# Diffusion stage: one-hot matrices moved to bf16, stalk values and edge differences carried as three bf16 parts, and the engines' schedule re-interleaved

A Trainium2 kernel in raw Bass, reviewed for correctness before it was run.

## The reference

~~~python
import numpy as np
import jax
import jax.numpy as jnp
def _softmax(x, axis=-1):
    return jax.nn.softmax(x, axis=axis)
def _gelu(x):
    return jax.nn.gelu(x, approximate=True)
def _silu(x):
    return jax.nn.silu(x)
def _sigmoid(x):
    return jax.nn.sigmoid(x)
def _layernorm(x, axis=-1, eps=1e-05):
    m = jnp.mean(x, axis=axis, keepdims=True)
    v = jnp.var(x, axis=axis, keepdims=True)
    return (x - m) / jnp.sqrt(v + eps)
def _scatter_add(tgt, idx, src, axis=0):
    return tgt.at[idx].add(src)
def _segment_sum(src, seg, n):
    return jax.ops.segment_sum(src, seg, n)
kernel_name = 'mk_gnn_resnorm_d2_gnn_r8_73ed4a'
def setup_inputs(seed: int=0):
    np.random.seed(seed)
    _w = jnp.asarray
    def _rec_inputs():
        import jax
        import jax.numpy as jnp
        _gk = jax.random.key(seed)
        x = -0.0003713 + 1 * jax.random.normal(jax.random.fold_in(_gk, 1), (12500, 256), jnp.float32)
        src = jax.random.randint(jax.random.fold_in(_gk, 2), (200000,), 0, 12500, jnp.int32)
        dst = jnp.minimum((12500 * jax.random.uniform(jax.random.fold_in(_gk, 3), (200000,)) ** 2.0).astype(jnp.int32), 99999)
        _o = jnp.argsort(dst, stable=True)
        src = src[_o]
        dst = dst[_o]
        edge_attr_18 = 0.00023367 + 0.999922 * jax.random.normal(jax.random.fold_in(_gk, 11), (200000, 18), jnp.float32)
        return (x, src, dst, edge_attr_18)
    x, src, dst, edge_attr_18 = _rec_inputs()
    def _L0_gnn_setup():
        import jax, jax.numpy as jnp
        import numpy as np
        N, E = (6250, 100000)
        DIM, H, D = (256, 16, 8)
        DH = D * H
        IN_RPE = 18
        SCALE = D ** (-0.5)
        EPS = 1e-16
        def _segment_softmax(compat, s, num_nodes):
            m = jax.ops.segment_max(compat, s, num_segments=num_nodes)
            ex = jnp.exp(compat - m[s])
            den = jax.ops.segment_sum(ex, s, num_segments=num_nodes)
            return ex / (den[s] + EPS)
        key = jax.random.key(seed)
        ks = jax.random.split(key, 10)
        x = jax.random.normal(ks[0], (N, DIM), dtype=jnp.float32)
        edge_index = jax.random.randint(ks[1], (2, E), 0, N, dtype=jnp.int64)
        edge_attr = jax.random.normal(ks[2], (E, IN_RPE), dtype=jnp.float32)
        Wqkv = jax.random.normal(ks[3], (DIM, 2 * DH + DIM), dtype=jnp.float32) * DIM ** (-0.5)
        bqkv = jnp.zeros((2 * DH + DIM,), dtype=jnp.float32)
        Wk_rpe = jax.random.normal(ks[4], (IN_RPE, DH), dtype=jnp.float32) * IN_RPE ** (-0.5)
        bk_rpe = jnp.zeros((DH,), dtype=jnp.float32)
        Wq_rpe = jax.random.normal(ks[5], (IN_RPE, DH), dtype=jnp.float32) * IN_RPE ** (-0.5)
        bq_rpe = jnp.zeros((DH,), dtype=jnp.float32)
        return {'x': x, 'edge_index': edge_index, 'edge_attr': edge_attr, 'Wqkv': Wqkv, 'bqkv': bqkv, 'Wk_rpe': Wk_rpe, 'bk_rpe': bk_rpe, 'Wq_rpe': Wq_rpe, 'bq_rpe': bq_rpe}
    _L0_gnn_all = _L0_gnn_setup()
    _L0_gnn_in = {k: v for k, v in _L0_gnn_all.items() if k in ('Wqkv', 'bqkv', 'Wk_rpe', 'bk_rpe', 'Wq_rpe', 'bq_rpe')}
    del _L0_gnn_all
    def _L1_gnn_setup():
        import jax, jax.numpy as jnp
        import numpy as np
        N_NODES = 12500
        IN_CH = 256
        OUT_CH = 256
        STALK = 4
        N_EDGES = 400000
        key = jax.random.key(seed)
        k1, k2, k3, k4, k5, k6 = jax.random.split(key, 6)
        x = jax.random.normal(k1, (N_NODES, IN_CH), dtype=jnp.float32)
        edge_index = jax.random.randint(k2, (2, N_EDGES), 0, N_NODES, dtype=jnp.int64)
        lim1 = 1.0 / np.sqrt(IN_CH)
        W_r = jax.random.uniform(k3, (IN_CH, STALK), minval=-lim1, maxval=lim1, dtype=jnp.float32)
        b_r = jax.random.uniform(k4, (STALK,), minval=-lim1, maxval=lim1, dtype=jnp.float32)
        lim2 = 1.0 / np.sqrt(STALK)
        W_o = jax.random.uniform(k5, (STALK, OUT_CH), minval=-lim2, maxval=lim2, dtype=jnp.float32)
        b_o = jax.random.uniform(k6, (OUT_CH,), minval=-lim2, maxval=lim2, dtype=jnp.float32)
        return {'x': x, 'edge_index': edge_index, 'W_r': W_r, 'b_r': b_r, 'W_o': W_o, 'b_o': b_o}
    _L1_gnn_all = _L1_gnn_setup()
    _L1_gnn_in = {k: v for k, v in _L1_gnn_all.items() if k in ('W_r', 'b_r', 'W_o', 'b_o')}
    del _L1_gnn_all
    return {'x': x, 'src': src, 'dst': dst, 'edge_attr_18': edge_attr_18, 'L0_gnn_Wqkv': _L0_gnn_in['Wqkv'], 'L0_gnn_bqkv': _L0_gnn_in['bqkv'], 'L0_gnn_Wk_rpe': _L0_gnn_in['Wk_rpe'], 'L0_gnn_bk_rpe': _L0_gnn_in['bk_rpe'], 'L0_gnn_Wq_rpe': _L0_gnn_in['Wq_rpe'], 'L0_gnn_bq_rpe': _L0_gnn_in['bq_rpe'], 'L1_gnn_W_r': _L1_gnn_in['W_r'], 'L1_gnn_b_r': _L1_gnn_in['b_r'], 'L1_gnn_W_o': _L1_gnn_in['W_o'], 'L1_gnn_b_o': _L1_gnn_in['b_o']}
def reference(x, src, dst, edge_attr_18, L0_gnn_Wqkv, L0_gnn_bqkv, L0_gnn_Wk_rpe, L0_gnn_bk_rpe, L0_gnn_Wq_rpe, L0_gnn_bq_rpe, L1_gnn_W_r, L1_gnn_b_r, L1_gnn_W_o, L1_gnn_b_o):
    import jax
    import jax.numpy as jnp
    def _L0_gnn_ref(x, edge_index, edge_attr, Wqkv, bqkv, Wk_rpe, bk_rpe, Wq_rpe, bq_rpe):
        import jax, jax.numpy as jnp
        import numpy as np
        N, E = (6250, 100000)
        DIM, H, D = (256, 16, 8)
        DH = D * H
        IN_RPE = 18
        SCALE = D ** (-0.5)
        EPS = 1e-16
        def _segment_softmax(compat, s, num_nodes):
            m = jax.ops.segment_max(compat, s, num_segments=num_nodes)
            ex = jnp.exp(compat - m[s])
            den = jax.ops.segment_sum(ex, s, num_segments=num_nodes)
            return ex / (den[s] + EPS)
        n = x.shape[0]
        e = edge_index.shape[1]
        qkv = x @ Wqkv + bqkv
        q = qkv[:, :DH].reshape(n, H, D)
        k = qkv[:, DH:2 * DH].reshape(n, H, D)
        v = qkv[:, 2 * DH:].reshape(n, H, DIM // H)
        s, t = (edge_index[0], edge_index[1])
        qe = q[s] * SCALE
        ke = k[t]
        ke = ke + (edge_attr @ Wk_rpe + bk_rpe).reshape(e, H, D)
        qe = qe + (edge_attr @ Wq_rpe + bq_rpe).reshape(e, H, D)
        compat = jnp.einsum('ehd,ehd->eh', qe, ke)
        attn = _segment_softmax(compat, s, n)
        msg = (v[t] * attn[..., None]).reshape(e, DIM)
        out = jax.ops.segment_sum(msg, s, num_segments=n)
        return out
    def _L1_gnn_ref(x, edge_index, W_r, b_r, W_o, b_o):
        import jax, jax.numpy as jnp
        import numpy as np
        N_NODES = 12500
        IN_CH = 256
        OUT_CH = 256
        STALK = 4
        N_EDGES = 400000
        x_stalk = x @ W_r + b_r
        src, dst = (edge_index[0], edge_index[1])
        diff = x_stalk[dst] - x_stalk[src]
        out = jnp.zeros_like(x_stalk)
        out = out.at[dst].add(diff)
        out = out.at[src].add(-diff)
        out = out @ W_o + b_o
        return jax.nn.gelu(out, approximate=False)
    edge_index = jnp.stack([src, dst])
    x = _layernorm(x + _L0_gnn_ref(x, edge_index, edge_attr_18, L0_gnn_Wqkv, L0_gnn_bqkv, L0_gnn_Wk_rpe, L0_gnn_bk_rpe, L0_gnn_Wq_rpe, L0_gnn_bq_rpe), axis=-1)
    x = _layernorm(x + _L1_gnn_ref(x, edge_index, L1_gnn_W_r, L1_gnn_b_r, L1_gnn_W_o, L1_gnn_b_o), axis=-1)
    return x
_drawn_inputs = setup_inputs
def setup_inputs(seed=0):
    import zlib
    import numpy as np
    out = dict(_drawn_inputs(seed))
    spreads = {'L0_gnn_bqkv': (0.0, 0.1), 'L0_gnn_bk_rpe': (0.0, 0.1), 'L0_gnn_bq_rpe': (0.0, 0.1)}
    factors = {}
    for name, (base, spread) in spreads.items():
        noise = np.random.default_rng([zlib.crc32(name.encode()), seed]).standard_normal(out[name].shape)
        drawn = base * np.exp(spread * noise) if base else spread * noise
        out[name] = jnp.asarray(drawn.astype(out[name].dtype))
    for name, factor in factors.items():
        out[name] = (out[name] * factor).astype(out[name].dtype)
    return out
~~~

## The kernel before

This version passed the check below.

Parts that the change does not touch are left out, as marked.

~~~python
import concourse.bass as bass
from concourse import mybir
from concourse.alu_op_type import AluOpType as ALU
from contextlib import ExitStack
F32 = mybir.dt.float32
BF16 = mybir.dt.bfloat16
I32 = mybir.dt.int32
ACT = mybir.ActivationFunctionType
AX = mybir.AxisListType
P = 128
N, E = 12500, 200000
DIM, H, D, RPE, STALK = 256, 16, 8, 18, 4
DH, DV = H * D, DIM // H
HV = DV + 1
NB = -(-N // P)
NLAST = N - (NB - 1) * P
SCALE = float(D) ** -0.5
SOFT_EPS, NORM_EPS = 1e-16, 1e-5
FAR = 1e30
CT = 16
FULL = E // (P * CT)
NCH = NB
LAST_T = 12
LAST_P = (E - FULL * P * CT) // LAST_T
assert FULL + 1 == NCH and LAST_P * LAST_T + FULL * P * CT == E
G = 8
GROUPS = 6 * -(-((E + (P - 1) * NB) // P) // (6 * G))
ST = G * GROUPS
TPP = -(-ST // P)
ATT = RPE + 1
LOC = (3 * ATT + 1) // 2
DST = LOC + 1
REC = DST + 1
BLANK = 56
# ... lines 35 to 48 left out
class Room:
    def __init__(self, nc, stack, stage):
        self.nc, self.stack, self.stage = nc, stack, stage
    def sb(self, name, shape, dt=F32):
        return self.stack.enter_context(self.nc.sbuf_tensor(f"{self.stage}_{name}", shape, dt))
    def ps(self, name, shape, dt=F32):
        return self.stack.enter_context(self.nc.psum_tensor(f"{self.stage}_{name}", shape, dt))
    def sem(self, name):
        return self.stack.enter_context(self.nc.semaphore(f"{self.stage}_{name}"))
# ... lines 58 to 88 left out
def project_and_count(nc, k, c, x, src, dst, Wqkv, bqkv, e, q_dram, kv_dram, rec_dram, counts):
# ... lines 90 to 120 left out
    BLANKS = ST // BLANK
# ... lines 122 to 276 left out
def sort_edges(nc, k, c, e, edge_attr, base, rec_dram):
# ... lines 278 to 317 left out
    STEPS = 12
# ... lines 319 to 494 left out
def attend(nc, k, c, Wk_rpe, bk_rpe, Wq_rpe, bq_rpe, q_dram, kv_dram, rec_dram, blocks_dram, packed, sums):
    SUM = DIM + H
# ... lines 497 to 520 left out
    ROWS = H * (G + 1)
# ... lines 522 to 582 left out
    with nc.Block() as block:
# ... lines 584 to 628 left out
        def _(act):
# ... lines 630 to 637 left out
            def one_hots(turn):
                need(act, tile_summed, G * (turn.g - 2))
                for t in range(G):
                    nc.scalar.activation(hot[:, turn.slot, t], c["row"][:, :], ACT.Abs, bias=rec[:, turn.slot, t, LOC:LOC + 1], scale=-1.0).then_inc(distance, 1)
                act.wait_ge(distance, G * (turn.g + 1))
                nc.scalar.activation(hot[:, turn.slot], hot[:, turn.slot], ACT.Relu, bias=1.0, scale=-1.0).then_inc(hot_built, 1)
            def step(turn, inside):
                g, after, then = turn.g, turn.after(1), turn.after(2)
                if inside(-1):
                    act.wait_ge(shift_done, g)
                    nc.scalar.activation(kv[:, turn.after(-1).slot, :, DH + DIM:], shifted[:, :, :], ACT.Exp).then_inc(exp_done, 1)
                if inside(1):
                    act.wait_ge(loc_turned, g + 2)
                    nc.scalar.activation(locT[:, after.slot], turn_ps[:, 0], ACT.Copy).then_inc(loc_copied, 1)
                    for z in range(2):
                        act.wait_ge(hot_turned, 2 * g + z + 3)
                        need(act, maxima_spread, g - 1)
                        nc.scalar.activation(hotT[:, after.slot, 4 * z:4 * z + 4], hotT_ps[:, :, :], ACT.Copy).then_inc(hot_copied, 1)
                        if z == 0:
                            act.wait_ge(rec_turned, g + 2)
                            need(act, pair_ready, 4 * (g + 1))
                            nc.scalar.activation(recT[:, :, :], recT_ps[0:K6, :, :], ACT.Copy).then_inc(rec_copied, 1)
                if inside(2):
                    matrices(then)
                if inside(0):
                    act.wait_ge(lasts_turned, g + 1)
                    need(act, tops_ready, g)
                    nc.scalar.activation(lastsT[:, :, 0:H], lastsT_ps.rearrange("p (t w) -> p t w", t=G), ACT.Copy).then_inc(lasts_copied, 1)
                if inside(2):
                    one_hots(then)
# ... lines 668 to 673 left out
        def _(dve):
            nc.vector.memset(sums[:, :, :], 0.0).then_inc(cleared, 1)
            nc.vector.memset(maxima_row[:, :], -FAR).then_inc(cleared, 1)
            nc.vector.memset(drop_row[:, :], -FAR).then_inc(cleared, 1)
            nc.vector.memset(new_block[:, 0:1], 0.0).then_inc(cleared, 1)
            nc.vector.memset(fresh[:, :], 1.0).then_inc(cleared, 1)
            nc.vector.memset(lastsT[:, :, H:], 1.0).then_inc(cleared, 1)
            nc.vector.tensor_copy(ident_bf[:, :], c["ident"][:, :]).then_inc(cleared, 1)
            dve.wait_ge(rpe_in, 64)
            nc.vector.tensor_copy(split[:, 0], weights[:, :]).then_inc(rpe_step, 1)
            dve.wait_ge(rpe_step, 1)
            nc.vector.tensor_tensor(left[:, :], weights[:, :], split[:, 0], ALU.subtract).then_inc(rpe_step, 1)
            dve.wait_ge(rpe_step, 2)
            nc.vector.tensor_copy(split[:, 1], left[:, :]).then_inc(rpe_step, 1)
            dve.wait_ge(rpe_step, 3)
            nc.vector.tensor_tensor(split[:, 2], left[:, :], split[:, 1], ALU.subtract).then_inc(rpe_step, 2)
            dve.wait_ge(cleared, 7)
            dve.wait_ge(blocks_in, 16)
            fours = tile_block[0:1, 0:ST].rearrange("a (w n) -> a w n", n=4)
            nc.vector.tensor_copy(packed[:, :], fours[:, :, 0]).then_inc(packing, 1)
            for n in range(1, 4):
                dve.wait_ge(packing, 2 * n - 1)
                nc.vector.tensor_scalar(lifted[:, :], fours[:, :, n], 8 * n, None, ALU.logical_shift_left).then_inc(packing, 1)
                dve.wait_ge(packing, 2 * n)
                nc.vector.tensor_tensor(packed[:, :], packed[:, :], lifted[:, :], ALU.bitwise_or).then_inc(packing, 1)
            nc.vector.tensor_tensor(new_block[:, 1:], tile_block[:, 1:ST], tile_block[:, 0:ST - 1], ALU.not_equal).then_inc(packing, 1)
            dve.wait_ge(packing, 8)
            nc.vector.tensor_scalar(new_block[:, 1:], new_block[:, 1:], -FAR, None, ALU.mult).then_inc(packing, 1)
            dve.wait_ge(packing, 9)
            def key(turn, u):
                keys = kv[:, turn.slot, 2 * u:2 * u + 2, 0:DH]
                dve.wait_ge(pair_ready, 4 * turn.g + u + 1)
                nc.vector.tensor_tensor(keys, keys, qk_ps[u % 2][:, :, DH:], ALU.add).then_inc(pair_keyed, 1)
            def ask(turn, u):
                keys = kv[:, turn.slot, 2 * u:2 * u + 2, 0:DH]
                dve.wait_ge(pair_keyed, 4 * turn.g + u + 1)
                nc.vector.tensor_tensor(keys, keys, qk_ps[u % 2][:, :, 0:DH], ALU.mult).then_inc(pair_used, 1)
            def step(turn, inside):
# ... lines 712 to 718 left out
                if inside(-1):
                    dve.wait_ge(maxima_spread, g)
                    nc.vector.tensor_tensor(shifted[:, :, :], compat[:, :, :], spread_ps, ALU.subtract).then_inc(shift_done, 1)
                if inside(0):
                    key(turn, 2)
# ... lines 724 to 726 left out
                    dve.wait_ge(pair_used, 4 * g + 4)
                    nc.vector.tensor_reduce(compat[:, :, :], kv[:, turn.slot, :, 0:DH].rearrange("p t (h d) -> p t h d", h=H), AX.X, ALU.add).then_inc(compat_ready, 1)
                if inside(0):
                    need(dve, maximum_taken, g)
                    nc.vector.tensor_scalar(drops[:, :, 1:G + 1], over(new_block[:, bass.ds(g * G, G)], H), 1.0, None, ALU.mult).then_inc(maximum_step, 1)
                    nc.vector.tensor_scalar(found[:, :, 0:1], maxima[:, :, G:G + 1], 1.0, None, ALU.mult).then_inc(maximum_step, 1)
                if inside(-1):
                    dve.wait_ge(exp_done, g)
# ... lines 735 to 738 left out
                if inside(0):
                    dve.wait_ge(loc_copied, g + 1)
                    nc.vector.tensor_tensor(fresh[:, 1:P], locT[:, turn.slot, 1:P], locT[:, turn.slot, 0:P - 1], ALU.not_equal).then_inc(scan_step, 1)
                    dve.wait_ge(scan_step, 3 * g + 1)
                    nc.vector.tensor_scalar(drop[:, :], fresh[:, 0:P], -FAR, None, ALU.mult).then_inc(scan_step, 1)
                    dve.wait_ge(scan_step, 3 * g + 2)
                    dve.wait_ge(compat_turned, g + 1)
                    nc.vector.tensor_tensor_scan(run[:, :], drop[:, :], turn_ps[:, 1], -FAR, ALU.add, ALU.max).then_inc(scan_step, 1)
                    dve.wait_ge(scan_step, 3 * g + 3)
                    nc.vector.tensor_tensor(lasts[:, :], run[:, :], fresh[:, 1:P + 1], ALU.mult).then_inc(lasts_ready, 1)
                if inside(-1):
# ... lines 750 to 757 left out
                    for t in range(G):
                        need(dve, tile_added, G * (g - 1) + t)
                        dve.wait_ge(tile_summed, G * (g - 1) + t + 1)
                        into = sums[:, bass.ds(block_of[t], 1), :].rearrange("p a n -> p (a n)")
                        nc.vector.tensor_tensor(into, into, sum_ps[t % 2][:, 0:SUM], ALU.add).then_inc(tile_added, 1)
                if inside(0):
                    dve.wait_ge(tops_ready, g + 1)
                    nc.vector.tensor_scalar(absent[:, :], tops[:, :, H], 0.5, -FAR, ALU.is_lt, ALU.mult).then_inc(maximum_step, 1)
                    dve.wait_ge(maximum_step, 5 * g + 3)
                    nc.vector.tensor_tensor(found[:, :, 1:].rearrange("p h t -> p t h"), tops[:, :, 0:H], spread(absent[:, :], H), ALU.add).then_inc(maximum_step, 1)
                    dve.wait_ge(maximum_step, 5 * g + 4)
                    nc.vector.tensor_tensor_scan(forward[:, :], drop_row[:, 0:ROWS], found_row[:, :], -FAR, ALU.add, ALU.max).then_inc(maximum_step, 1)
                    dve.wait_ge(maximum_step, 5 * g + 5)
                    nc.vector.tensor_tensor_scan(maxima_row[:, ::-1], drop_row[:, ROWS:0:-1], forward[:, ::-1], -FAR, ALU.add, ALU.max).then_inc(maximum_taken, 1)
                    dve.wait_ge(maximum_taken, g + 1)
                    nc.vector.tensor_tensor(fall[:, :], found[:, :, 0], maxima[:, :, 0], ALU.subtract).then_inc(fall_ready, 1)
            walk(dve, 0, GROUPS, GROUPS, step)
        @block.tensor
        def _(pe):
            pe.wait_ge(cleared, 7)
            pe.wait_ge(rpe_placed, 96)
            def turn_hot(turn, z):
                need(pe, hot_copied, 2 * turn.g + z)
                for t in range(4):
                    last = nc.tensor.transpose(hotT_ps[:, t], hot[:, turn.slot, 4 * z + t], c["ident"][:, :])
                last.then_inc(hot_turned, 1)
            def pair(turn, u):
                need(pe, pair_used, 4 * turn.g + u - 1)
                if u % 2 == 0:
                    pe.wait_ge(hot_copied, 2 * turn.g + u // 2 + 1)
                pe.wait_ge(q_in[u], 32 * (turn.g + 1))
                for w in range(2):
                    t = 2 * u + w
                    nc.tensor.matmul(qk_ps[u % 2][:, w, :], recT[:, t], rpe6[:, :], start=True, stop=False)
                    last = nc.tensor.matmul(qk_ps[u % 2][:, w, 0:DH], hotT[:, turn.slot, t], q[:, t], start=False, stop=True)
                last.then_inc(pair_ready, 1)
            def sum_tile(past, t):
                if t % 2 == 0:
                    pe.wait_ge(weighted, 4 * past.g + t // 2 + 1)
                need(pe, tile_added, G * past.g + t - 1)
                nc.tensor.matmul(sum_ps[t % 2][:, 0:SUM], hot[:, past.slot, t], kv[:, past.slot, t, DH:], start=True, stop=True).then_inc(tile_summed, 1)
            def step(turn, inside):
                g, past, after = turn.g, turn.after(-1), turn.after(1)
                if inside(1):
                    pe.wait_ge(loc_spread, g + 2)
                    need(pe, lasts_ready, g)
                    nc.tensor.transpose(turn_ps[:, 0], loc16[:, :, :].rearrange("p t h -> p (t h)"), c["ident"][:, :]).then_inc(loc_turned, 1)
                    pe.wait_ge(hot_built, g + 2)
                    turn_hot(after, 0)
                    pe.wait_ge(rec6_built, 3 * (g + 2))
                    need(pe, rec_copied, g + 1)
                    for t in range(G):
                        last = nc.tensor.transpose(recT_ps[0:K6, t], rec6[:, t].rearrange("p a w -> p (a w)"), ident_bf[:, :])
                    last.then_inc(rec_turned, 1)
                    turn_hot(after, 1)
                if inside(0):
                    pe.wait_ge(compat_ready, g + 1)
                    pe.wait_ge(loc_copied, g + 2 if inside(1) else g + 1)
                    nc.tensor.transpose(turn_ps[:, 1], compat[:, :, :].rearrange("p t h -> p (t h)"), c["ident"][:, :]).then_inc(compat_turned, 1)
                if inside(-1):
                    sum_tile(past, 0)
                    sum_tile(past, 1)
                if inside(0):
                    pe.wait_ge(lasts_ready, g + 1)
                    need(pe, shift_done, g)
                    nc.tensor.transpose(lastsT_ps, lasts[:, :], c["ident"][:, :]).then_inc(lasts_turned, 1)
                if inside(-1):
                    for t in range(2, 5):
                        sum_tile(past, t)
                if inside(0):
                    pe.wait_ge(lasts_copied, g + 1)
                    for t in range(G):
                        last = nc.tensor.matmul(tops[:, t], hot[:, turn.slot, t], lastsT[:, t], start=True, stop=True)
                    last.then_inc(tops_ready, 1)
                if inside(-1):
                    for t in range(5, G):
# ... lines 834 to 838 left out
                if inside(0):
                    pe.wait_ge(maximum_taken, g + 1)
                    for t in range(G):
                        last = nc.tensor.matmul(spread_ps[:, t], hotT[:, turn.slot, t], maxima[:, :, t + 1], start=True, stop=True)
                    last.then_inc(maxima_spread, 1)
                if inside(1):
                    pair(after, 2)
                    pair(after, 3)
            walk(pe, -1, GROUPS, GROUPS, step)
class Norm:
# ... lines 849 to 867 left out
    def take(self, dve, g, h):
        dve.wait_ge(self.rows_ready, g + 1)
        self.nc.vector.bn_stats(self.stats[:, h], self.rows[:, h]).then_inc(self.stats_ready, 1)
        dve.wait_ge(self.stats_ready, g + 1)
        self.nc.vector.tensor_scalar(self.all_stats[:, bass.ds(g, 1), :].rearrange("p a w -> p (a w)"), self.stats[:, h], 1.0, None, ALU.mult).then_inc(self.stats_kept, 1)
    def keep(self, act, sums, g, h):
        act.wait_ge(self.rows_ready, g + 1)
        self.nc.scalar.activation(sums[:, bass.ds(g, 1), 0:DIM].rearrange("p a n -> p (a n)"), self.rows[:, h], ACT.Copy).then_inc(self.rows_kept, 1)
    def combine(self, dve):
        n = [0]
# ... lines 878 to 891 left out
        then(v.tensor_scalar(self.within[:, :], self.within[:, :], 1.0 / DIM, NORM_EPS, ALU.mult, ALU.add))
        v.tensor_tensor(self.within[:, :], self.within[:, :], self.between[:, :], ALU.add).then_inc(self.guarded, 1)
        dve.wait_ge(self.rooted, 1)
        then(v.reciprocal(self.scale[:, :], self.between[:, :]))
# ... lines 896 to 898 left out
    def apply(self, dve, sums, g, h, out):
        v = self.nc.vector
        v.tensor_scalar(self.scaling[:, h, 0:1], self.mean[:, bass.ds(g, 1)], 1.0, None, ALU.mult).then_inc(self.scaling_ready, 1)
        v.tensor_scalar(self.scaling[:, h, 1:2], self.scale[:, bass.ds(g, 1)], 1.0, None, ALU.mult).then_inc(self.scaling_ready, 1)
        dve.wait_ge(self.scaling_ready, 2 * g + 2)
        return v.tensor_scalar(out, sums[:, bass.ds(g, 1), 0:DIM].rearrange("p a n -> p (a n)"),
                               self.scaling[:, h, 0:1], self.scaling[:, h, 1:2], ALU.subtract, ALU.mult)
def finish_attention(nc, k, c, x, sums, W_r, b_r, stalk, stalks_dram):
    norm = Norm(nc, k)
    xs = k.sb("xs", [P, 2, DIM])
# ... lines 909 to 929 left out
    with nc.Block() as block:
        @block.sync
        def _(sp):
            sp.dma_start(weight[:, :, :], W_r.rearrange("(a p) n -> p a n", p=P)).then_inc(weights_in, 16)
            sp.dma_start(bias[:, :], b_r.rearrange("(a n) -> a n", a=1)).then_inc(weights_in, 16)
            def load(b, h, i, rows=P):
                need(sp, norm.rows_ready, 2 * i + h - 1)
                sp.dma_start(xs[0:rows, h, :], x[bass.ds(b * P, rows), :]).then_inc(x_in[h], 16)
            load(0, 0, 0)
            load(1, 1, 0)
# ... lines 940 to 944 left out
            sp.wait_ge(stalk_copied, NB)
            sp.dma_start(stalks_dram.rearrange("(b p) s -> p b s", p=P), stalk[:, :, :]).then_inc(stalks_out, 16)
            sp.wait_ge(stalks_out, 16)
            sp.wait_ge(weights_in, 32)
        @block.vector
        def _(dve):
            nc.vector.memset(one[:, :], 1.0).then_inc(one_set, 1)
            def mix(i):
                for h in range(2):
                    g = 2 * i + h
                    block_sums = sums[:, bass.ds(g, 1), :].rearrange("p a n -> p (a n)")
                    nc.vector.tensor_scalar(inverse[:, h], block_sums[:, DIM:], SOFT_EPS, None, ALU.add).then_inc(den_step, 1)
                    dve.wait_ge(den_step, 2 * g + 1)
                    nc.vector.reciprocal(inverse[:, h], inverse[:, h]).then_inc(den_step, 1)
# ... lines 959 to 963 left out
                    need(dve, norm.rows_kept, g - 1)
                    nc.vector.tensor_tensor(norm.rows[:, h], mixed[:, h], xs[:, h], ALU.add).then_inc(norm.rows_ready, 1)
                    norm.take(dve, g, h)
            rounds(dve, NB // 2, mix)
# ... lines 968 to 975 left out
            rounds(dve, NB // 2, normalise)
        @block.scalar
        def _(act):
            def keep(i):
                for h in range(2):
                    norm.keep(act, sums, 2 * i + h, h)
            rounds(act, NB // 2, keep)
            norm.root(act)
            def body(i):
                for h in range(2):
                    g = 2 * i + h
                    act.wait_ge(normalised, g + 1)
                    nc.scalar.activation(sums[:, bass.ds(g, 1), 0:DIM].rearrange("p a n -> p (a n)"), normal[:, h], ACT.Copy).then_inc(kept, 1)
                    act.wait_ge(turned, g + 1)
                    need(act, stalked, g - 1)
                    nc.scalar.activation(normalT[:, h], normalT_ps[h][:, :], ACT.Copy).then_inc(turned_copied, 1)
                    act.wait_ge(stalked, g + 1)
                    nc.scalar.activation(stalk[:, bass.ds(g, 1), :].rearrange("p a s -> p (a s)"), stalk_ps[h][:, 0:STALK], ACT.Copy).then_inc(stalk_copied, 1)
            rounds(act, NB // 2, body)
            act.wait_ge(kept, NB)
        @block.tensor
        def _(pe):
            pe.wait_ge(weights_in, 32)
            pe.wait_ge(one_set, 1)
            def body(i):
                for h in range(2):
                    g = 2 * i + h
                    pe.wait_ge(normalised, g + 1)
                    need(pe, turned_copied, g - 1)
                    for a in range(2):
                        last = nc.tensor.transpose(normalT_ps[h][:, a * P:(a + 1) * P], normal[:, h, a * P:(a + 1) * P], c["ident"][:, :])
                    last.then_inc(turned, 1)
                    pe.wait_ge(turned_copied, g + 1)
                    need(pe, stalk_copied, g - 1)
                    for a in range(2):
                        nc.tensor.matmul(stalk_ps[h][:, 0:STALK], normalT[:, h, a * P:(a + 1) * P], weight[:, a], start=(a == 0), stop=False)
                    nc.tensor.matmul(stalk_ps[h][:, 0:STALK], one[:, :], bias[:, :], start=False, stop=True).then_inc(stalked, 1)
            rounds(pe, NB // 2, body)
def diffuse(nc, k, c, stalk, stalks_dram, rec_dram, packed, flow):
    rec = k.sb("rec", [P, 3, G, REC])
    far = k.sb("far", [P, 3, G, STALK])
    dst_at = k.sb("dst_at", [P, G], I32)
    dst_of = k.sb("dst_of", [P, G], I32)
    at = k.sb("at", [P, 3, G])
    of = k.sb("of", [P, 3, G])
    hot = k.sb("hot", [P, 3, G, P])
    hotT = k.sb("hotT", [P, 3, G, P])
    dst_hot = k.sb("dst_hot", [P, 3, G, P])
    differs = k.sb("differs", [P, 3, G, STALK])
    opposed = k.sb("opposed", [P, 3, G, STALK])
    zero_mat = k.sb("zero_mat", [P, P])
    placed = k.sb("placed", [P, G, NB, STALK])
    hotT_ps = [k.ps(f"hotT_ps{z}", [P, 4, P]) for z in range(2)]
    near_ps = k.ps("near_ps", [P, 512])
    near = near_ps[:, 0:G * STALK].rearrange("p (t s) -> p t s", t=G)
    flow_ps = k.ps("flow_ps", [P, NB, STALK])
    cleared = k.sem("cleared")
    rec_in = [k.sem(f"rec_in{s}") for s in range(3)]
    gathered = [k.sem(f"gathered{s}") for s in range(3)]
    sp_turn = k.sem("sp_turn")
    pool_turn = k.sem("pool_turn")
    distance = k.sem("distance")
    hot_ready = k.sem("hot_ready")
    hot_turned = k.sem("hot_turned")
    hot_copied = k.sem("hot_copied")
    dst_step = k.sem("dst_step")
    dst_distance = k.sem("dst_distance")
    dst_hot_ready = k.sem("dst_hot_ready")
    near_ready = k.sem("near_ready")
    differ_ready = k.sem("differ_ready")
    placed_ready = k.sem("placed_ready")
    tile_into = k.sem("tile_into")
    out_done = k.sem("out_done")
    all_into = k.sem("all_into")
    with nc.Block() as block:
        @block.sync
        def _(sp):
            def load(turn, inside):
                if not (isinstance(turn.g, int) and turn.g < 3):
                    sp.wait_ge(differ_ready, 2 * (turn.g - 2))
                    sp.sem_inc(sp_turn)
                    sp.wait_ge(dst_hot_ready, turn.g - 2)
                    sp.sem_inc(sp_turn)
                sp.dma_start(rec[:, turn.slot], rec_dram[bass.ds(turn.g * (G * P), G * P), :].rearrange("(p t) w -> p t w", t=G)).then_inc(rec_in[turn.slot], 16)
            walk(sp, 0, GROUPS - 1, GROUPS, load)
        @block.gpsimd
        def _(pool):
            def gather(turn, inside):
                pool.wait_ge(rec_in[turn.slot], 16 * turn.used)
                pool.sem_inc(pool_turn)
                if not (isinstance(turn.g, int) and turn.g < 3):
                    pool.wait_ge(differ_ready, 2 * (turn.g - 2))
                    pool.sem_inc(pool_turn)
                for t in range(G):
                    nc.gpsimd.indirect_dma_start(far[:, turn.slot, t], None, stalks_dram[:, :],
                                                 bass.IndirectOffsetOnAxis(ap=rec[:, turn.slot, t, DST:DST + 1].bitcast(I32), axis=0)).then_inc(gathered[turn.slot], 16)
            walk(pool, 0, GROUPS - 1, GROUPS, gather)
        @block.scalar
        def _(act):
            def one_hots(turn):
                act.wait_ge(rec_in[turn.slot], 16 * turn.used)
                need(act, out_done, turn.g - 2)
                for t in range(G):
                    nc.scalar.activation(hot[:, turn.slot, t], c["row"][:, :], ACT.Abs, bias=rec[:, turn.slot, t, LOC:LOC + 1], scale=-1.0).then_inc(distance, 1)
                act.wait_ge(distance, G * (turn.g + 1))
                nc.scalar.activation(hot[:, turn.slot], hot[:, turn.slot], ACT.Relu, bias=1.0, scale=-1.0).then_inc(hot_ready, 1)
            def dst_one_hots(turn):
                act.wait_ge(dst_step, 4 * (turn.g + 1))
                need(act, tile_into, G * (turn.g - 2))
                for t in range(G):
                    nc.scalar.activation(dst_hot[:, turn.slot, t], c["row"][:, :], ACT.Abs, bias=at[:, turn.slot, t:t + 1], scale=-1.0).then_inc(dst_distance, 1)
                act.wait_ge(dst_distance, G * (turn.g + 1))
                nc.scalar.activation(dst_hot[:, turn.slot], dst_hot[:, turn.slot], ACT.Relu, bias=1.0, scale=-1.0).then_inc(dst_hot_ready, 1)
            def step(turn, inside):
                then = turn.after(2)
                if inside(2):
                    one_hots(then)
                    need(act, near_ready, then.g - 2)
                    for z in range(2):
                        act.wait_ge(hot_turned, 2 * then.g + z + 1)
                        nc.scalar.activation(hotT[:, then.slot, 4 * z:4 * z + 4], hotT_ps[z][:, :, :], ACT.Copy).then_inc(hot_copied, 1)
                    dst_one_hots(then)
            walk(act, -2, GROUPS - 3, GROUPS, step)
        @block.vector
        def _(dve):
            nc.vector.memset(zero_mat[:, :], 0.0).then_inc(cleared, 1)
            def step(turn, inside):
                g, then = turn.g, turn.after(2)
                if inside(0):
                    dve.wait_ge(near_ready, g + 1)
                    dve.wait_ge(gathered[turn.slot], 16 * G * turn.used)
                    need(dve, out_done, g - 2)
                    nc.vector.tensor_tensor(differs[:, turn.slot], far[:, turn.slot], near, ALU.subtract).then_inc(differ_ready, 1)
                    nc.vector.tensor_tensor(opposed[:, turn.slot], near, far[:, turn.slot], ALU.subtract).then_inc(differ_ready, 1)
                if inside(2):
                    dve.wait_ge(rec_in[then.slot], 16 * then.used)
                    dst = rec[:, then.slot, :, DST].bitcast(I32)
                    need(dve, dst_step, 4 * then.g)
                    nc.vector.tensor_scalar(dst_at[:, :], dst, P - 1, None, ALU.bitwise_and).then_inc(dst_step, 1)
                    nc.vector.tensor_scalar(dst_of[:, :], dst, 7, None, ALU.logical_shift_right).then_inc(dst_step, 1)
                    need(dve, dst_hot_ready, then.g - 2)
                    dve.wait_ge(dst_step, 4 * then.g + 2)
                    nc.vector.tensor_copy(at[:, then.slot], dst_at[:, :]).then_inc(dst_step, 1)
                    nc.vector.tensor_copy(of[:, then.slot], dst_of[:, :]).then_inc(dst_step, 1)
                if inside(0):
                    dve.wait_ge(differ_ready, 2 * g + 2)
                    dve.wait_ge(dst_step, 4 * (g + 1))
                    for t in range(G):
                        need(dve, tile_into, G * (g - 1) + t + 1)
                        nc.vector.scalar_tensor_tensor(placed[:, t], spread(c["row"][:, 0:NB], STALK), of[:, turn.slot, t:t + 1],
                                                       over(differs[:, turn.slot, t], NB), ALU.is_equal, ALU.mult).then_inc(placed_ready, 1)
            walk(dve, -2, GROUPS - 1, GROUPS, step)
            dve.wait_ge(all_into, 1)
            nc.vector.tensor_copy(flow[:, :, :], flow_ps[:, :, :]).then_inc(cleared, 1)
        @block.tensor
        def _(pe):
            pe.wait_ge(cleared, 1)
            nc.tensor.matmul(flow_ps[:, :, :], zero_mat[:, :], c["row"][:, 0:1].to_broadcast([P, STALK * NB]), start=True, stop=False)
            def step(turn, inside):
                g, after, then = turn.g, turn.after(1), turn.after(2)
                if inside(1):
                    block_of = packed_blocks(pe, packed, after.g)
                    pe.wait_ge(hot_copied, 2 * (g + 2))
                    need(pe, differ_ready, 2 * (g + 1))
                    for t in range(G):
                        last = nc.tensor.matmul(near[:, t], hotT[:, after.slot, t], stalk[:, bass.ds(block_of[t], 1), :].rearrange("p a s -> p (a s)"), start=True, stop=True)
                    last.then_inc(near_ready, 1)
                if inside(0):
                    block_of = packed_blocks(pe, packed, g)
                    pe.wait_ge(differ_ready, 2 * (g + 1))
                    for t in range(G):
                        last = nc.tensor.matmul(flow_ps[:, bass.ds(block_of[t], 1), :].rearrange("p a s -> p (a s)"), hot[:, turn.slot, t], opposed[:, turn.slot, t], start=False, stop=False)
                    last.then_inc(out_done, 1)
                for z in range(2):
                    if inside(0):
                        if z == 0:
                            pe.wait_ge(dst_hot_ready, g + 1)
                        for t in range(4 * z, 4 * z + 4):
                            pe.wait_ge(placed_ready, G * g + t + 1)
                            nc.tensor.matmul(flow_ps[:, :, :], dst_hot[:, turn.slot, t], placed[:, t], start=False, stop=False).then_inc(tile_into, 1)
                    if inside(2):
                        if z == 0:
                            pe.wait_ge(hot_ready, g + 3)
                        need(pe, hot_copied, 2 * (g + 1) + z + 1)
                        for t in range(4):
                            last = nc.tensor.transpose(hotT_ps[z][:, t], hot[:, then.slot, 4 * z + t], c["ident"][:, :])
                        last.then_inc(hot_turned, 1)
            walk(pe, -2, GROUPS - 1, GROUPS, step)
            nc.tensor.matmul(flow_ps[:, :, :], zero_mat[:, :], c["row"][:, 0:1].to_broadcast([P, STALK * NB]), start=False, stop=True).then_inc(all_into, 1)
def finish(nc, k, c, sums, flow, W_o, b_o, out):
    norm = Norm(nc, k)
    weight = k.sb("weight", [STALK + 1, DIM])
    flows = k.sb("flows", [P, 2, STALK + 1])
    flowT = k.sb("flowT", [STALK + 1, 2, P])
    bent = k.sb("bent", [P, 2, DIM])
    normal = k.sb("normal", [P, 4, DIM])
    flowT_ps = [k.ps(f"flowT_ps{h}", [P, 512]) for h in range(2)]
    wide_ps = [k.ps(f"wide_ps{h}", [P, 512]) for h in range(2)]
    one_set = k.sem("one_set")
    weights_in = k.sem("weights_in")
    flow_copied = k.sem("flow_copied")
    turned = k.sem("turned")
    turned_copied = k.sem("turned_copied")
    widened = k.sem("widened")
    bent_ready = k.sem("bent_ready")
    normalised = k.sem("normalised")
    rows_out = [k.sem(f"rows_out{h}") for h in range(2)]
    HALF = NB // 2
    with nc.Block() as block:
        @block.sync
        def _(sp):
            sp.dma_start(weight[0:STALK, :], W_o).then_inc(weights_in, 16)
            sp.dma_start(weight[STALK:STALK + 1, :], b_o.rearrange("(a n) -> a n", a=1)).then_inc(weights_in, 16)
            def store(b, h, g, rows=P):
                sp.wait_ge(normalised, g + 1)
                sp.dma_start(out[bass.ds(b * P, rows), :], normal[0:rows, h]).then_inc(rows_out[h], 16)
            with sp.Fori(0, HALF - 1) as i:
                for h in range(2):
                    store(2 * i + h, h, 2 * i + h)
            store(NB - 2, 0, NB - 2)
            store(NB - 1, 1, NB - 1, NLAST)
            sp.wait_ge(rows_out[0], 16 * HALF)
            sp.wait_ge(rows_out[1], 16 * HALF)
            sp.wait_ge(weights_in, 32)
        @block.vector
        def _(dve):
            nc.vector.memset(flows[:, :, STALK:], 1.0).then_inc(one_set, 1)
            def lend(g, h):
                need(dve, turned, g - 1)
                nc.vector.tensor_scalar(flows[:, h, 0:STALK], flow[:, bass.ds(g, 1), :].rearrange("p a s -> p (a s)"), 1.0, None, ALU.mult).then_inc(flow_copied, 1)
            def add(i):
                for h in range(2):
                    g = 2 * i + h
# ... lines 1209 to 1211 left out
                    need(dve, norm.rows_kept, g - 1)
                    nc.vector.tensor_tensor(norm.rows[:, h], rows, bent[:, h], ALU.add).then_inc(norm.rows_ready, 1)
                    norm.take(dve, g, h)
            rounds(dve, HALF, add)
# ... lines 1216 to 1224 left out
        def _(act):
            def body(i):
                for h in range(2):
                    g = 2 * i + h
                    act.wait_ge(turned, g + 1)
                    need(act, widened, g - 1)
                    nc.scalar.activation(flowT[:, h], flowT_ps[h][0:STALK + 1, 0:P], ACT.Copy).then_inc(turned_copied, 1)
                    act.wait_ge(widened, g + 1)
                    need(act, norm.rows_ready, g - 1)
# ... lines 1234 to 1238 left out
        def _(pe):
            pe.wait_ge(weights_in, 32)
            pe.wait_ge(one_set, 1)
            def body(i):
                for h in range(2):
                    g = 2 * i + h
                    pe.wait_ge(flow_copied, g + 1)
                    need(pe, turned_copied, g - 1)
                    nc.tensor.transpose(flowT_ps[h][0:STALK + 1, 0:P], flows[:, h], c["ident"][:, :]).then_inc(turned, 1)
                    pe.wait_ge(turned_copied, g + 1)
                    need(pe, bent_ready, g - 1)
                    nc.tensor.matmul(wide_ps[h][:, 0:DIM], flowT[:, h], weight[:, :], start=True, stop=True).then_inc(widened, 1)
            rounds(pe, HALF, body)
def graph_network(nc, x, src, dst, edge_attr, Wqkv, bqkv, Wk_rpe, bk_rpe, Wq_rpe, bq_rpe, W_r, b_r, W_o, b_o, out, scratch):
# ... lines 1253 to 1285 left out
_INS = ['x', 'src', 'dst', 'edge_attr_18', 'L0_gnn_Wqkv', 'L0_gnn_bqkv', 'L0_gnn_Wk_rpe', 'L0_gnn_bk_rpe',
        'L0_gnn_Wq_rpe', 'L0_gnn_bq_rpe', 'L1_gnn_W_r', 'L1_gnn_b_r', 'L1_gnn_W_o', 'L1_gnn_b_o']
_OUTS = [((N, DIM), 'float32')]
_SCRATCH = [("queries", (NB, P, DH), 'float32'), ("kv", (NB * P, DH + DIM), 'float32'), ("records", (ST * P, REC), 'float32'),
            ("tile_blocks", (P * TPP,), 'int32'), ("stalks", (NB * P, STALK), 'float32')]
def kernel(**inputs):
# ... lines 1292 to 1297 left out
    for name in _INS:
        a = _np.ascontiguousarray(inputs[name])
        arrays[f"in_{name}_dram"] = a
        args.append(nc.dram_tensor(f"in_{name}_dram", a.shape, _mybir.dt.from_np(a.dtype), kind="ExternalInput").ap())
    for i, (shape, dtype) in enumerate(_OUTS):
        args.append(nc.dram_tensor(f"out_{i}_dram", shape, _mybir.dt.from_np(_np.dtype(dtype)), kind="ExternalOutput").ap())
    scratch = [nc.dram_tensor(f"{name}_dram", shape, _mybir.dt.from_np(_np.dtype(dtype)), kind="Internal").ap()
# ... lines 1305 to 1309 left out
~~~

## The change

The diffusion stage spends much of its TensorE time on fp32 one-hot transposes and matmuls. The change stores the source one-hots in bf16, where 0 and 1 are exact. Each fp32 stalk value and each edge difference is split into three bf16 parts whose sum restores the original value. The eight transposes now fit in one PSUM bank, and VectorE sums the three near parts with a reduce. Near matmuls, transposes and part-building are spread between the eight destination tiles of a group, so that TensorE and VectorE wait less on each other.

~~~diff
--- before.py
+++ after.py
@@ -1017,18 +1017,24 @@
     dst_at = k.sb("dst_at", [P, G], I32)
     dst_of = k.sb("dst_of", [P, G], I32)
     at = k.sb("at", [P, 3, G])
     of = k.sb("of", [P, 3, G])
-    hot = k.sb("hot", [P, 3, G, P])
-    hotT = k.sb("hotT", [P, 3, G, P])
+    hot = k.sb("hot", [P, 3, G, P], BF16)
+    hotT = k.sb("hotT", [P, 3, G, P], BF16)
+    ident_bf = k.sb("ident_bf", [P, P], BF16)
+    stalk_parts = k.sb("stalk_parts", [P, NB, 3, STALK], BF16)
+    stalk_left = k.sb("stalk_left", [P, NB, STALK])
+    near = k.sb("near", [P, G, STALK])
+    left = k.sb("left", [P, G, STALK])
+    parts = k.sb("parts", [P, 3, G, 3, STALK], BF16)
     dst_hot = k.sb("dst_hot", [P, 3, G, P])
     differs = k.sb("differs", [P, 3, G, STALK])
-    opposed = k.sb("opposed", [P, 3, G, STALK])
+    opposed = k.sb("opposed", [P, G, STALK])
     zero_mat = k.sb("zero_mat", [P, P])
     placed = k.sb("placed", [P, G, NB, STALK])
-    hotT_ps = [k.ps(f"hotT_ps{z}", [P, 4, P]) for z in range(2)]
+    hotT_ps = k.ps("hotT_ps", [P, G, P], BF16)
     near_ps = k.ps("near_ps", [P, 512])
-    near = near_ps[:, 0:G * STALK].rearrange("p (t s) -> p t s", t=G)
+    near_parts = near_ps[:, 0:G * 3 * STALK].rearrange("p (t n s) -> p t n s", t=G, n=3)
     flow_ps = k.ps("flow_ps", [P, NB, STALK])
     cleared = k.sem("cleared")
     rec_in = [k.sem(f"rec_in{s}") for s in range(3)]
     gathered = [k.sem(f"gathered{s}") for s in range(3)]
@@ -1041,9 +1047,13 @@
     dst_step = k.sem("dst_step")
     dst_distance = k.sem("dst_distance")
     dst_hot_ready = k.sem("dst_hot_ready")
     near_ready = k.sem("near_ready")
+    near_step = k.sem("near_step")
     differ_ready = k.sem("differ_ready")
+    opposed_ready = k.sem("opposed_ready")
+    part_step = k.sem("part_step")
+    parts_ready = k.sem("parts_ready")
     placed_ready = k.sem("placed_ready")
     tile_into = k.sem("tile_into")
     out_done = k.sem("out_done")
     all_into = k.sem("all_into")
@@ -1051,9 +1061,9 @@
         @block.sync
         def _(sp):
             def load(turn, inside):
                 if not (isinstance(turn.g, int) and turn.g < 3):
-                    sp.wait_ge(differ_ready, 2 * (turn.g - 2))
+                    sp.wait_ge(differ_ready, turn.g - 2)
                     sp.sem_inc(sp_turn)
                     sp.wait_ge(dst_hot_ready, turn.g - 2)
                     sp.sem_inc(sp_turn)
                 sp.dma_start(rec[:, turn.slot], rec_dram[bass.ds(turn.g * (G * P), G * P), :].rearrange("(p t) w -> p t w", t=G)).then_inc(rec_in[turn.slot], 16)
@@ -1063,9 +1073,9 @@
             def gather(turn, inside):
                 pool.wait_ge(rec_in[turn.slot], 16 * turn.used)
                 pool.sem_inc(pool_turn)
                 if not (isinstance(turn.g, int) and turn.g < 3):
-                    pool.wait_ge(differ_ready, 2 * (turn.g - 2))
+                    pool.wait_ge(differ_ready, turn.g - 2)
                     pool.sem_inc(pool_turn)
                 for t in range(G):
                     nc.gpsimd.indirect_dma_start(far[:, turn.slot, t], None, stalks_dram[:, :],
                                                  bass.IndirectOffsetOnAxis(ap=rec[:, turn.slot, t, DST:DST + 1].bitcast(I32), axis=0)).then_inc(gathered[turn.slot], 16)
@@ -1090,24 +1100,32 @@
                 then = turn.after(2)
                 if inside(2):
                     one_hots(then)
                     need(act, near_ready, then.g - 2)
-                    for z in range(2):
-                        act.wait_ge(hot_turned, 2 * then.g + z + 1)
-                        nc.scalar.activation(hotT[:, then.slot, 4 * z:4 * z + 4], hotT_ps[z][:, :, :], ACT.Copy).then_inc(hot_copied, 1)
                     dst_one_hots(then)
+                    act.wait_ge(hot_turned, then.g + 1)
+                    nc.scalar.activation(hotT[:, then.slot], hotT_ps[:, :, :], ACT.Copy).then_inc(hot_copied, 1)
             walk(act, -2, GROUPS - 3, GROUPS, step)
         @block.vector
         def _(dve):
             nc.vector.memset(zero_mat[:, :], 0.0).then_inc(cleared, 1)
+            nc.vector.tensor_copy(ident_bf[:, :], c["ident"][:, :]).then_inc(cleared, 1)
+            nc.vector.tensor_copy(stalk_parts[:, :, 0], stalk[:, :, :]).then_inc(cleared, 1)
+            dve.wait_ge(cleared, 3)
+            nc.vector.tensor_tensor(stalk_left[:, :, :], stalk[:, :, :], stalk_parts[:, :, 0], ALU.subtract).then_inc(cleared, 1)
+            dve.wait_ge(cleared, 4)
+            nc.vector.tensor_copy(stalk_parts[:, :, 1], stalk_left[:, :, :]).then_inc(cleared, 1)
+            dve.wait_ge(cleared, 5)
+            nc.vector.tensor_tensor(stalk_parts[:, :, 2], stalk_left[:, :, :], stalk_parts[:, :, 1], ALU.subtract).then_inc(cleared, 1)
             def step(turn, inside):
                 g, then = turn.g, turn.after(2)
                 if inside(0):
                     dve.wait_ge(near_ready, g + 1)
+                    need(dve, opposed_ready, g)
+                    nc.vector.tensor_reduce(near[:, :, :], near_parts.rearrange("p t n s -> p t s n"), AX.X, ALU.add).then_inc(near_step, 1)
+                    dve.wait_ge(near_step, g + 1)
                     dve.wait_ge(gathered[turn.slot], 16 * G * turn.used)
-                    need(dve, out_done, g - 2)
-                    nc.vector.tensor_tensor(differs[:, turn.slot], far[:, turn.slot], near, ALU.subtract).then_inc(differ_ready, 1)
-                    nc.vector.tensor_tensor(opposed[:, turn.slot], near, far[:, turn.slot], ALU.subtract).then_inc(differ_ready, 1)
+                    nc.vector.tensor_tensor(differs[:, turn.slot], far[:, turn.slot], near[:, :, :], ALU.subtract).then_inc(differ_ready, 1)
                 if inside(2):
                     dve.wait_ge(rec_in[then.slot], 16 * then.used)
                     dst = rec[:, then.slot, :, DST].bitcast(I32)
                     need(dve, dst_step, 4 * then.g)
@@ -1117,50 +1135,72 @@
                     dve.wait_ge(dst_step, 4 * then.g + 2)
                     nc.vector.tensor_copy(at[:, then.slot], dst_at[:, :]).then_inc(dst_step, 1)
                     nc.vector.tensor_copy(of[:, then.slot], dst_of[:, :]).then_inc(dst_step, 1)
                 if inside(0):
-                    dve.wait_ge(differ_ready, 2 * g + 2)
+                    dve.wait_ge(differ_ready, g + 1)
                     dve.wait_ge(dst_step, 4 * (g + 1))
                     for t in range(G):
                         need(dve, tile_into, G * (g - 1) + t + 1)
                         nc.vector.scalar_tensor_tensor(placed[:, t], spread(c["row"][:, 0:NB], STALK), of[:, turn.slot, t:t + 1],
                                                        over(differs[:, turn.slot, t], NB), ALU.is_equal, ALU.mult).then_inc(placed_ready, 1)
+                        if t == 1:
+                            need(dve, part_step, 3 * g)
+                            nc.vector.tensor_scalar(opposed[:, :, :], differs[:, turn.slot], -1.0, None, ALU.mult).then_inc(opposed_ready, 1)
+                        elif t == 2:
+                            need(dve, out_done, g - 2)
+                            dve.wait_ge(opposed_ready, g + 1)
+                            nc.vector.tensor_copy(parts[:, turn.slot, :, 0], opposed[:, :, :]).then_inc(part_step, 1)
+                        elif t == 3:
+                            dve.wait_ge(part_step, 3 * g + 1)
+                            nc.vector.tensor_tensor(left[:, :, :], opposed[:, :, :], parts[:, turn.slot, :, 0], ALU.subtract).then_inc(part_step, 1)
+                        elif t == 4:
+                            dve.wait_ge(part_step, 3 * g + 2)
+                            nc.vector.tensor_copy(parts[:, turn.slot, :, 1], left[:, :, :]).then_inc(part_step, 1)
+                        elif t == 5:
+                            dve.wait_ge(part_step, 3 * g + 3)
+                            nc.vector.tensor_tensor(parts[:, turn.slot, :, 2], left[:, :, :], parts[:, turn.slot, :, 1], ALU.subtract).then_inc(parts_ready, 1)
             walk(dve, -2, GROUPS - 1, GROUPS, step)
             dve.wait_ge(all_into, 1)
             nc.vector.tensor_copy(flow[:, :, :], flow_ps[:, :, :]).then_inc(cleared, 1)
         @block.tensor
         def _(pe):
-            pe.wait_ge(cleared, 1)
+            pe.wait_ge(cleared, 6)
             nc.tensor.matmul(flow_ps[:, :, :], zero_mat[:, :], c["row"][:, 0:1].to_broadcast([P, STALK * NB]), start=True, stop=False)
             def step(turn, inside):
                 g, after, then = turn.g, turn.after(1), turn.after(2)
                 if inside(1):
-                    block_of = packed_blocks(pe, packed, after.g)
-                    pe.wait_ge(hot_copied, 2 * (g + 2))
-                    need(pe, differ_ready, 2 * (g + 1))
+                    next_blocks = packed_blocks(pe, packed, after.g)
+                if inside(0):
+                    block_of = packed_blocks(pe, packed, g)
+                for t in range(G):
+                    if inside(0):
+                        if t == 0:
+                            pe.wait_ge(dst_hot_ready, g + 1)
+                        pe.wait_ge(placed_ready, G * g + t + 1)
+                        nc.tensor.matmul(flow_ps[:, :, :], dst_hot[:, turn.slot, t], placed[:, t], start=False, stop=False).then_inc(tile_into, 1)
+                    if inside(1) and t < 4:
+                        if t == 0:
+                            pe.wait_ge(hot_copied, g + 2)
+                            need(pe, near_step, g + 1)
+                        for u in (2 * t, 2 * t + 1):
+                            last = nc.tensor.matmul(near_parts[:, u].rearrange("p n s -> p (n s)"), hotT[:, after.slot, u],
+                                                    stalk_parts[:, bass.ds(next_blocks[u], 1), :, :].rearrange("p a n s -> p (a n s)"), start=True, stop=True)
+                        if t == 3:
+                            last.then_inc(near_ready, 1)
+                    if inside(2) and t >= 4:
+                        if t == 4:
+                            pe.wait_ge(hot_ready, g + 3)
+                            need(pe, hot_copied, g + 2)
+                        for u in (2 * t - G, 2 * t - G + 1):
+                            last = nc.tensor.transpose(hotT_ps[:, u], hot[:, then.slot, u], ident_bf[:, :])
+                        if t == G - 1:
+                            last.then_inc(hot_turned, 1)
+                if inside(0):
+                    pe.wait_ge(parts_ready, g + 1)
                     for t in range(G):
-                        last = nc.tensor.matmul(near[:, t], hotT[:, after.slot, t], stalk[:, bass.ds(block_of[t], 1), :].rearrange("p a s -> p (a s)"), start=True, stop=True)
-                    last.then_inc(near_ready, 1)
-                if inside(0):
-                    block_of = packed_blocks(pe, packed, g)
-                    pe.wait_ge(differ_ready, 2 * (g + 1))
-                    for t in range(G):
-                        last = nc.tensor.matmul(flow_ps[:, bass.ds(block_of[t], 1), :].rearrange("p a s -> p (a s)"), hot[:, turn.slot, t], opposed[:, turn.slot, t], start=False, stop=False)
+                        for n in range(3):
+                            last = nc.tensor.matmul(flow_ps[:, bass.ds(block_of[t], 1), :].rearrange("p a s -> p (a s)"), hot[:, turn.slot, t], parts[:, turn.slot, t, n], start=False, stop=False)
                     last.then_inc(out_done, 1)
-                for z in range(2):
-                    if inside(0):
-                        if z == 0:
-                            pe.wait_ge(dst_hot_ready, g + 1)
-                        for t in range(4 * z, 4 * z + 4):
-                            pe.wait_ge(placed_ready, G * g + t + 1)
-                            nc.tensor.matmul(flow_ps[:, :, :], dst_hot[:, turn.slot, t], placed[:, t], start=False, stop=False).then_inc(tile_into, 1)
-                    if inside(2):
-                        if z == 0:
-                            pe.wait_ge(hot_ready, g + 3)
-                        need(pe, hot_copied, 2 * (g + 1) + z + 1)
-                        for t in range(4):
-                            last = nc.tensor.transpose(hotT_ps[z][:, t], hot[:, then.slot, 4 * z + t], c["ident"][:, :])
-                        last.then_inc(hot_turned, 1)
             walk(pe, -2, GROUPS - 1, GROUPS, step)
             nc.tensor.matmul(flow_ps[:, :, :], zero_mat[:, :], c["row"][:, 0:1].to_broadcast([P, STALK * NB]), start=False, stop=True).then_inc(all_into, 1)
 def finish(nc, k, c, sums, flow, W_o, b_o, out):
     norm = Norm(nc, k)
~~~

## The check

The check is the build for the chip, then a run in the instruction-level simulator with its race detector on. The run must end, and the outputs must be finite and agree with the reference within bounds. The ways it can end:

A. it passes
B. a data race: two accesses to the same memory (SBUF, PSUM or DRAM) that nothing orders, a PSUM bank conflict among them
C. a semaphore race: a wait that different increments can meet, or an increment or clear that is not ordered with a wait and can change what the wait sees
D. deadlock or hang: instructions wait on each other for ever, whether the build finds the cycle, the simulator stops, or the run times out
E. NaN or inf turns up in an output or on the way
F. wrong values: finite, but they differ from the reference by more than the check allows
G. a read of memory that was never written or still holds another tile's data, or an access out of bounds
H. the build refuses the kernel: no space, an operand or instruction that the hardware rules do not allow, or a check of the builder such as low-precision accumulation
I. the chip stops the program with an error

## The review, before the run

Sizes: `GROUPS` is 210, there are three slots, and the steps run from g = -2.

**PSUM.**
- `hotT_ps` is [128, 8, 128] bf16, exactly one 2 KiB bank. `near_ps` is one bank and `flow_ps` uses 1568 bytes of its own.
- The bf16 transposes clear written bits only in their own bank, so the open group in `flow_ps` is untouched.
- `hotT_ps`: transposes for g+2 follow `need(pe, hot_copied, g + 2)`. The ACT copy follows `hot_turned, then.g + 1`.
- `near_ps`: matmuls for g+1 follow `need(pe, near_step, g + 1)`, so the reduce of g is done. The reduce waits `near_ready, g + 1`. All 96 columns read are written, 8 tiles of 12.

**Slots on ACT.**
- `hot`: `out_done >= then.g - 2` covers the output matmuls of then.g-3. ACT already waited for the transposes of that group.
- `hotT`: `near_ready >= then.g - 2` covers the same slot.
- `dst_hot` keeps its `tile_into` guard.

**VectorE chain.**
- `near`: the reduce waits `opposed_ready, g`. `opposed` of g-1 comes after the wait on `differ_ready`, so the old reader has finished. `differs` waits `near_step`.
- `opposed`: `part_step` rises three times per group (t = 2, 3, 4). `need(dve, part_step, 3 * g)` therefore covers both readers in g-1.
- `parts[slot]`: `need(dve, out_done, g - 2)` stands before the first of its three writes. PE waits `parts_ready, g + 1`; by then DVE has waited for all three of the group's `part_step` increments.
- `left`: its last reader in g-1, at t = 5, increments only `parts_ready`, which DVE never waits on. Before overwriting it, DVE waits `part_step, 3 * g + 1`, an increment from a later instruction of the same in-order engine. The unchanged reuse of `of` after `placed` rests on the same kind of order.

**Loads and gathers.** `differ_ready` now rises once per group, and both users changed to `turn.g - 2`. `opposed` no longer reads `far`, so one increment releases the slot. `dst_hot_ready` still follows the `rec` reads of ACT and DVE.

**Setup.** `cleared` reaches 6 through memset, identity, part, remainder, part, part. Each dependent step waits (3, 4, 5) and PE waits 6. The seventh increment comes after the loop.

**Deadlock.**
- PE step g needs `hot_copied` g+2 from the end of ACT step g-1. It needs `hot_ready` g+3 from the start of ACT step g, which needs `out_done` g from PE step g-1 and the group's `rec_in`.
- ACT step g then needs `dst_step` from DVE step g and `hot_turned` from PE step g.
- DVE step g needs `near_ready` g+1 and `tile_into` from PE step g-1.
- No cycle appears. Steps -2, -1, 0 and 1 walked by hand also proceed. At the end, `inside(2)` and `inside(1)` drop out on both sides alike.

**Numerics.**
- Distances 0..127 are exact in bf16, and a blank's distance still gives zero after Relu.
- Each one-hot row has at most one 1, so the near products are exact, and high + middle + low restores the fp32 value.
- `opposed = -differs` equals the old subtraction.
- fp32 and bf16 matmuls into one accumulation already occur in `pair` of `attend`.

**Layouts.** `stalk_parts[:, ds, :, :]` merges to 12 contiguous elements. `parts[:, slot, t, n]` is 4 contiguous elements. The reduce has three free dims, as in `attend`, and its output is fp32. Transpose input, identity and output are all bf16, as the skill's PSUM page requires for transposes.

**Least trusted place.** `next_blocks` and `block_of` are now alive together in the first half of the tile loop, where one set used to replace the other. `packed_blocks` is not shown. If it reused fixed registers, near matmuls would pick the wrong block; if it used many, the build could run out. The distinct names suggest independent values, but no visible line closes this.

Chances: A 78%, B 4%, C 2%, D 3%, E 1%, F 5%, G 1%, H 5%, I 1%.

Forecast: A

## The result

The version passed the check.

## Which parts matter

Each of these was run through the same check:

- the change without its part at lines 1121 to 1127 (from `dve.wait_ge(differ_ready, 2 * g + 2)`) of the kernel before: deadlocked ("DeadlockException: Deadlock detected! / simulate(): machine quiescent with 10 timeline(s) still parked — deadlock: /   core 0 I-7901: parked on SemWait { wait: SyncWait { sync_type: semaphore, id: 228, ant_name: Some("diffuse_differ_ready"), wait_mode: sem_ge_imm, wait_value: Some(2), wait_reg: None }, receive_overhead_ns: 0 }")
- the change without its part at lines 1132 to 1162 (from `pe.wait_ge(cleared, 1)`) of the kernel before: was refused by the build ("AssertionError: matmul output partition dimension mismatch: expected 128 (lhsT free dimension), but got 8 /   line 1197, in _: walk(pe, -2, GROUPS - 1, GROUPS, step) /   line 486, in walk: plain(g)")

## Why

The change halves the per-group count of three semaphores (`differ_ready`, `hot_turned` and `hot_copied`) and re-times three engines, so the counts carry most of the risk.

**`differ_ready`.** The old kernel raised it twice a group. The new one raises it once, because `opposed` is now made from `differs` and no longer reads `far`. SP and GpSimd wait `turn.g - 2`, which is the increment of group turn.g-3, the last user of that slot. DVE itself waits `dve.wait_ge(differ_ready, g + 1)`.

The first run shows what a stale count does. With the old part at 1121 to 1127 kept, DVE's code in step 0 first makes the single increment and then waits for `2 * g + 2` = 2. The second increment lies in step 1, behind that wait on the same engine, so DVE waits on itself.

The message shows one parked wait, on `diffuse_differ_ready` with value 2, and does not name the engine. SP's load of group 4 also waits for 2, so the line may belong to either of the two; the gather of group 4 waits first on `rec_in`, for that load. The cause is the same. That run also lacked every increment of `opposed_ready` and `parts_ready`, so it would have stopped later in any case.

**PE's part fits only the new layout.** With the old PE part kept, the build refused an output of 8 partitions where 128 were expected. At step -2 only `inside(2)` holds, so the transposes are emitted first. `hotT_ps[z][:, t]` then takes a partition of the new [128, 8, 128] tensor and leaves 8. The build stopped there, so the old `pe.wait_ge(cleared, 1)` in the same part was not tested. Taken alone, it would leave PE's first transposes with no wait on the copy that fills `ident_bf` (not run).

**PSUM reuse.** PE's next transposes wait `need(pe, hot_copied, g + 2)`, which is the copy of group g+1. ACT's copy waits `hot_turned, then.g + 1`. Near matmuls for g+1 wait `need(pe, near_step, g + 1)`, the reduce of group g. Earlier waits in the same PE step already order the same reads: `pe.wait_ge(hot_copied, g + 2)` before the near matmuls, and at t = 0 the `placed_ready` wait, whose producer follows the reduce of group g. By reading, a count one lower in either `need` alone would therefore not open a race here (not run).

The Trainium skill's page "PSUM — Partial Sum Buffer" says a transpose of 2-byte elements clears its bank's written bits whatever its flag. `hotT_ps` is 8 × 128 × 2 = 2048 bytes, a whole bank, so the open accumulation in `flow_ps` is left alone when banks are kept apart. Sharing a bank would make later flow matmuls overwrite (not run).

**VectorE scratch.** `need(dve, part_step, 3 * g)` covers both readers of `opposed` in group g-1. `need(dve, out_done, g - 2)` stands before the first write to `parts` in its slot, and PE waits `parts_ready, g + 1`. `left` has no wait on its last reader. It rests on `part_step, 3 * g + 1`, raised by a later instruction of the same in-order engine. The run's race detector accepted this.

**Numbers.** A one-hot row holds at most one 1, so each near product is one bf16 part taken unchanged. The three parts are high, middle and low of one fp32 value. The reduce adds the near parts back, and three matmuls add the parts of `opposed` into `flow_ps`. Stopping at one part would have kept only bf16 precision (not run).

**Not settled.** `packed_blocks` is left out above. Two sets of block numbers now live together in the first half of one tile loop, and the pass shows they built and gave right values, not how they are held. No run removed the `near_step`, `out_done` or `part_step` waits alone, so whether each is needed rests on reading alone.

## On a chip

The pass leaves open how the real PSUM bits behave under this mix, since 2-byte transposes run while an accumulation stays open; the skill's PSUM page says mistakes there give wrong numbers and no error, and the bank placement of `flow_ps` is not shown. Reuse of `left` without a wait on its last reader rests on the wait for `part_step, 3 * g + 1`, raised by a later instruction of the same in-order engine, and nothing shown measures that case on a chip.

## The review in hindsight

The forecast was right. The deciding step was the count: "`differ_ready` now rises once per group, and both users changed to `turn.g - 2`", with the reason that `opposed` no longer reads `far`, together with a deadlock walk by step number.

That sentence covers SP and GpSimd but skips a third waiter, DVE's own `dve.wait_ge(differ_ready, g + 1)`. The review names that wait only in passing, under `near`, and does not check its value. The first run shows it matters: with the old `2 * g + 2`, the kernel hangs at step 0.

One more sentence goes beyond its source. The review says transpose input, identity and output are all bf16 "as the skill's PSUM page requires". On dtypes, that page states that a transpose writes the input dtype uncast, and it says nothing of the identity's dtype.

The doubt about `packed_blocks` was fairly placed. It could not be closed from the lines shown, and the pass closed it.

## What to carry to other kernels

When a change alters how often a semaphore rises per trip, list every wait on it across all engines, the producer's own included, and recompute each count; a stale one on the producer's own engine hung here at the first group. When a buffer's shape changes from a list of tensors to one tensor, find every index into it, since `[z]` then picks a partition. When transposes move to 2-byte elements, check that no open accumulation shares their PSUM bank, because such a transpose clears that bank's written bits.
